# A change to a kernel

A Trainium2 kernel in Tile for eight cores. Each change is traced through the code before it is run; then its result is given, and at the end why.

## The inputs

From the reference program:

~~~python
kernel_name = 'mk_adaln_ffn_d2_seqx_r8_3965dc'
~~~

The reference program's inputs, by name, type and shape, before any split over the cores:

~~~text
x: bfloat16 [8, 128, 128]
cond_8: bfloat16 [8, 8]
L0_cond_W_base: bfloat16 [128, 128]
L0_cond_b_base: bfloat16 [128]
L0_cond_As: bfloat16 [8, 16, 128]
L0_cond_Bs: bfloat16 [8, 128, 16]
L0_ffn_router_w: bfloat16 [8, 128]
L0_ffn_w1: bfloat16 [8, 512, 128]
L0_ffn_b1: bfloat16 [8, 512]
L0_ffn_w2: bfloat16 [8, 128, 512]
L0_ffn_b2: bfloat16 [8, 128]
L1_cond_W_up: bfloat16 [8, 256, 128]
L1_cond_b_up: bfloat16 [8, 256]
L1_cond_W_gate: bfloat16 [8, 256, 128]
L1_cond_b_gate: bfloat16 [8, 256]
L1_cond_W_down: bfloat16 [8, 128, 256]
L1_cond_b_down: bfloat16 [8, 128]
L1_ffn_Wg: bfloat16 [128, 8]
L1_ffn_W1: bfloat16 [8, 128, 512]
L1_ffn_b1: bfloat16 [8, 512]
L1_ffn_W2: bfloat16 [8, 512, 128]
L1_ffn_b2: bfloat16 [8, 128]
~~~

## The kernel

This version passes the check below.

~~~python
import concourse.bass as bass
from concourse import mybir
from concourse.masks import make_identity
A = mybir.ActivationFunctionType
O = mybir.AluOpType
E = mybir.EngineType
BF = mybir.dt.bfloat16
F32 = mybir.dt.float32
ALL8 = ("core_a", "core_b", "hbm")
GROUPS = [list(range(8))]
class Late:
    def __init__(self, make, root=None, idx=None):
        self.make, self.root, self.idx, self.tile = make, root, idx, None
    def __getitem__(self, idx):
        if Late.emitting:
            return self.get()[idx]
        return Late(None, self, idx)
    def get(self):
        if self.root is not None:
            return self.root.get()[self.idx]
        if self.tile is None:
            self.tile = self.make()
        return self.tile
Late.emitting = False
def real(x):
    return x.get() if isinstance(x, Late) else x
ORDER = [
    0, 1, 2, 23, 25, 3, 4, 24, 5, 69, 26, 6, 65, 7, 27, 66, 28, 8, 9, 29, 10, 15, 11, 31, 30, 32, 70, 71, 13,
    33, 72, 16, 73, 75, 76, 74, 17, 34, 77, 14, 18, 78, 19, 35, 36, 37, 38, 39, 40, 67, 20, 102, 79, 103, 104,
    80, 81, 82, 83, 41, 84, 85, 105, 42, 93, 94, 86, 95, 106, 43, 44, 96, 97, 87, 98, 107, 99, 100, 45, 110,
    111, 88, 108, 112, 46, 113, 68, 101, 114, 90, 115, 109, 116, 89, 117, 127, 128, 129, 21, 12, 130, 47, 22,
    118, 119, 120, 131, 121, 122, 132, 48, 133, 134, 92, 135, 123, 136, 49, 137, 138, 124, 139, 141, 50, 142,
    143, 125, 149, 140, 144, 150, 126, 151, 145, 51, 152, 146, 162, 91, 52, 163, 164, 165, 147, 170, 179, 53,
    180, 181, 166, 153, 182, 171, 148, 172, 54, 221, 167, 222, 187, 183, 168, 173, 184, 223, 188, 224, 169,
    185, 189, 55, 174, 155, 190, 227, 193, 186, 194, 60, 195, 201, 228, 191, 196, 202, 203, 61, 225, 204, 207,
    197, 208, 209, 226, 210, 63, 156, 198, 157, 158, 205, 159, 160, 199, 211, 57, 256, 257, 258, 259, 200,
    212, 215, 216, 56, 217, 229, 59, 161, 213, 154, 218, 264, 214, 265, 58, 266, 267, 230, 219, 231, 176, 62,
    232, 175, 241, 177, 242, 233, 243, 64, 244, 178, 192, 235, 245, 236, 237, 206, 220, 234, 246, 238, 239,
    247, 250, 240, 249, 251, 268, 248, 252, 253, 254, 255, 269, 274, 272, 270, 260, 271, 273, 290, 275, 276,
    278, 277, 261, 280, 262, 263, 279, 283, 284, 282, 289, 281, 285, 286, 291, 287, 288, 292, 293, 294, 295,
    296, 299, 300, 297, 310, 311, 305, 301, 312, 313, 298, 315, 303, 302, 325, 326, 327, 314, 328, 304, 316,
    317, 318, 306, 307, 308, 320, 319, 321, 330, 309, 322, 355, 323, 356, 331, 357, 358, 359, 324, 360, 361,
    362, 338, 339, 334, 363, 364, 365, 329, 366, 367, 335, 368, 332, 369, 370, 371, 399, 333, 372, 373, 374,
    375, 376, 377, 378, 400, 403, 336, 337, 407, 404, 379, 380, 340, 341, 408, 342, 343, 401, 344, 345, 346,
    347, 348, 402, 349, 350, 351, 352, 381, 353, 411, 405, 406, 354, 419, 412, 415, 409, 420, 382, 383, 384,
    385, 386, 387, 388, 416, 389, 390, 391, 413, 392, 393, 394, 395, 414, 410, 396, 397, 422, 421, 423, 424,
    425, 398, 426, 427, 417, 428, 418, 429, 430, 431,
]
class Plan:
    def __init__(self):
        self.ops = []
    def op(self, eng, dur, fn, **how):
        self.ops.append(fn)
    def emit(self):
        assert sorted(ORDER) == list(range(len(self.ops)))
        for i in ORDER:
            self.ops[i]()
RELU = "AAAVAVAM"
PRE = ""
RANKS = ((0, "V", 5), (1, "V", 0), (2, "V", 5), (3, "A", 2), (4, "V", 0), (5, "A", 5), (7, "A", 0), (6, "V", 2))
HIDB = "VV"
NOUT = 2
ON_DVE = (4, 6, 7)
def input_shard_spec():
    return {"x": (ALL8, None, None), "cond_8": (ALL8, None)}
def kernel(tc, ins, outs):
    nc = tc.nc
    out = outs[0]
    ins = {k: v[tuple(slice(None) for _ in v.shape)] for k, v in ins.items()}
    with tc.sbuf_pool(name="sb", bufs=1) as P, tc.psum_pool(name="ps", bufs=1) as Q:
        def fch(t, q):
            return t[:, 256 * (q // 2) + q % 2:256 * (q // 2) + 256:2]
        def sb(name, shape, dt=BF):
            return P.tile(shape, dt, name=name)
        def ps(name, shape, bank, dt=F32):
            return Late(lambda: Q.tile(shape, dt, name=name, offset=2048 * bank))
        x_tc = sb("x_tc", [128, 128])
        wbase = sb("wbase", [128, 128])
        as_n = sb("as_n", [128, 128])
        bs_n = sb("bs_n", [128, 8, 16])
        w_er = sb("w_er", [128, 1])
        condr = sb("condr", [1, 8])
        padA = sb("padA", [128, 896])
        rw_n, b1r, b2r, bbase = padA[:, 0:128], padA[:, 128:640], padA[:, 640:768], padA[:, 768:896]
        padB = sb("padB", [128, 1152])
        B2b = sb("B2b", [128, 2, 4, 128])
        B1r, bd_r = padB[:, 0:512], padB[:, 512:640]
        bu_r, bg_r = padB[:, 640:896], padB[:, 896:1152]
        w1n = [sb(f"w1n{e}", [128, 4, 128]) for e in range(4)]
        w2n = [sb(f"w2n{e}", [128, 512]) for e in range(4)]
        wo1 = sb("wo1", [128, 2, 128])
        wo2 = sb("wo2", [128, 512])
        sd1 = sb("sd1", [128, 256])
        sd2 = sb("sd2", [128, 256])
        RW1 = sb("RW1", [128, 8, 256])
        RW2 = sb("RW2", [128, 8, 256])
        wu_n = sb("wu_n", [128, 2, 128])
        wg_n = sb("wg_n", [128, 2, 128])
        wd_n = sb("wd_n", [128, 256])
        wgs = sb("wgs", [128, 8])
        W1 = [sb(f"W1_{q}", [128, 2, 512]) for q in range(4)]
        W2 = [sb(f"W2_{q}", [128, 2, 4, 128]) for q in range(4)]
        idf = sb("idf", [128, 128], F32)
        idb = sb("idb", [128, 128])
        sel = sb("sel", [128, 8, 128])
        ones = sb("ones", [128, 128])
        LT = sb("LT", [128, 128])
        LA = sb("LA", [64, 8, 64])
        negm = sb("negm", [128, 1], F32)
        wdg = sb("wdg", [128, 2, 128], F32)
        wgd = sb("wgd", [128, 128])
        gbp = sb("gbp", [128, 128])
        warm = sb("warm", [128, 128])
        bsT = sb("bsT", [128, 128])
        weh = sb("weh", [128, 128])
        wel = sb("wel", [128, 128])
        xT = sb("xT", [128, 128])
        xch = sb("xch", [128, 128])
        xcl = sb("xcl", [128, 128])
        rwT = sb("rwT", [128, 8])
        b1c = sb("b1c", [128, 4, 8], F32)
        wT = [sb(f"wT{e}", [128, 8, 128]) for e in range(4)]
        yv = [sb(f"yv{i}", [128, 128]) for i in range(8)]
        dg = [sb(f"dg{i}", [128, 128]) for i in range(8)]
        ye = [sb(f"ye{i}", [128, 4, 128]) for i in range(2)]
        ids = sb("ids", [128, 8])
        dm = [sb(f"dm{i}", [128, 128]) for i in range(8)]
        g = sb("g", [128, 8], F32)
        gT = sb("gT", [128, 128])
        x1h = sb("x1h", [128, 128])
        x1l = sb("x1l", [128, 128])
        wuT = sb("wuT", [128, 6, 128])
        bdc = sb("bdc", [128, 1])
        hb = [sb(f"h{i}", [128, 4, 128]) for i in range(4)]
        hg = [sb(f"hg{i}", [128, 4, 128]) for i in range(8)]
        cmax = sb("cmax", [1, 8], F32)
        cidx = sb("cidx", [1, 8], mybir.dt.uint32)
        lg = sb("lg", [128, 8], F32)
        m8 = sb("m8", [128, 8], F32)
        th = sb("th", [128, 8], F32)
        ee = sb("ee", [128, 8], F32)
        em = sb("em", [128, 8], F32)
        zz = [sb(f"zz{i}", [128, 1], F32) for i in range(4)]
        sil = [sb(f"sil{j}", [128, 128], F32) for j in range(2)]
        hid = [sb(f"hid{j}", [128, 128], F32) for j in range(2)]
        hidb = [sb(f"hidb{j}", [128, 128]) for j in range(2)]
        xc1 = sb("xc1", [128, 128])
        sc = sb("sc", [128, 8], F32)
        nsc = sb("nsc", [128, 8], F32)
        G = sb("G", [128, 8], F32)
        cnt = [sb(f"cnt{e}", [128, 1], F32) for e in range(8)]
        gm = [sb(f"gm{e}", [128, 1], F32) for e in range(8)]
        ob = sb("ob", [128, 128])
        every = [sb(f"every{i}", [128 // NOUT, 1024]) for i in range(NOUT)]
        jv = [sb(f"jv{e}", [128, 1024]) for e in range(8)]
        def dummies(n, bank):
            if n:
                d = Q.tile([128, 128], F32, name="dum", offset=2048 * bank)
                for _ in range(n):
                    nc.tensor.matmul(d[:], lhsT=warm[:], rhs=warm[:], start=True, stop=True)
        plan = Plan()
        Late.emitting = False
        op = plan.op
        N1 = 0.065
        cold = [1.0]
        def mm(out, lhsT, rhs, start, stop, r, bank, n=128, w=(), f32=False, at=0.0, boost=0.0):
            def emit():
                nc.tensor.matmul(real(out), lhsT=lhsT, rhs=rhs, start=start, stop=stop, skip_group_check=True)
            op("PE", max(0.03, N1 * cold[0] * n / 128) * (4 if f32 else 1), emit, r=r, w=w, bank=bank, at=at, boost=boost)
        def tr(out, in_, ident, r, bank, n=128, at=0.0):
            op("PE", max(0.03, N1 * cold[0] * n / 128), lambda: nc.tensor.transpose(real(out), in_, ident), r=r, bank=bank, at=at)
        def act(dur, fn, r=(), w=(), bank=(), **k):
            op("ACT", dur, fn, r=r, w=w, bank=bank, **k)
        def dve(dur, fn, r=(), w=(), bank=(), **k):
            op("DVE", dur, fn, r=r, w=w, bank=bank, **k)
        def pool(dur, fn, r=(), w=(), **k):
            op("POOL", dur, fn, r=r, w=w, **k)
        V, S, T, PL = nc.vector, nc.scalar, nc.tensor, nc.gpsimd
        with tc.manual_schedule():
            V.memset(warm[:], 0.0)
            make_identity(nc, idf[:])
            V.memset(padA[:].bitcast(F32), 0.0)
            V.memset(ones[:].bitcast(F32), 0.0)
            V.memset(ones[0:1], 1.0)
            V.tensor_copy(idb[:], idf[:])
            V.memset(wo2[64:128].bitcast(F32), 0.0)
            V.memset(gbp[:].bitcast(F32), 0.0)
            V.memset(padB[:].bitcast(F32), 0.0)
            V.memset(LT[:].bitcast(F32), 0.0)
            V.memset(negm[:], -1.0)
            V.memset(negm[0:8], 0.0)
            V.memset(wdg[:], 0.0)
            V.memset(wgd[:].bitcast(F32), 0.0)
            nc.sync.dma_start(out=bs_n[:], in_=ins["L0_cond_Bs"].rearrange("e o r -> o e r"))
            S.preload_act_table_set("silu_and_others")
            S.dma_start(out=x_tc[:], in_=ins["x"][0])
            pid = S.partition_id()
            S.dma_start(out=wo1[:], in_=ins["L0_ffn_w1"][4:8].rearrange("e (h p j) c -> (e h) p j c", h=2, j=2)[bass.ds(pid, 1)].rearrange("a p j c -> p (a j) c"))
            S.dma_start(out=wo2[0:64], in_=ins["L0_ffn_w2"][4:8].rearrange("e (h c) f -> (e h) c f", h=2)[bass.ds(pid, 1)].rearrange("a c f -> c (a f)"))
            nc.sync.dma_start(out=as_n[:], in_=ins["L0_cond_As"].rearrange("e r c -> (e r) c"))
            nc.sync.dma_start(out=wbase[:], in_=ins["L0_cond_W_base"])
            PL.dma_start(out=w_er[:], in_=ins["cond_8"][0].unsqueeze(1).to_broadcast([8, 16]))
            PL.dma_start(out=condr[:], in_=ins["cond_8"])
            PL.dma_start(out=bbase[0:1], in_=ins["L0_cond_b_base"].unsqueeze(0))
            PL.dma_start(out=rw_n[0:8], in_=ins["L0_ffn_router_w"])
            PL.dma_start(out=b1r[0:8], in_=ins["L0_ffn_b1"])
            PL.dma_start(out=b2r[0:8], in_=ins["L0_ffn_b2"])
            def loads(*es):
                for e in es:
                    nc.sync.dma_start(out=w1n[e][:].rearrange("p (h j) c -> p h j c", h=2), in_=ins["L0_ffn_w1"][e].rearrange("(h p j) c -> p h j c", h=2, j=2))
                    nc.sync.dma_start(out=w2n[e][:], in_=ins["L0_ffn_w2"][e])
            loads(0, 1, 2, 3)
            share_cc = tc.collective(replica_groups=GROUPS, shared_outs=[RW1[:], RW2[:]], sems=2)
            cc1 = share_cc.__enter__()
            dummies(17, 6)
            fill = ps("fill", [128, 128], 3)
            def filler(at):
                op("PE", 0.107, lambda: nc.tensor.matmul(fill[:], lhsT=warm[:], rhs=warm[:], start=True, stop=True), bank=[3], at=at)
            for q in range(13):
                filler((2.45, 2.56, 2.67, 2.95, 3.06, 3.17, 3.28, 3.39, 3.6, 3.7, 3.8, 3.9, 4.0)[q])
            T_OWN = 4.9
            t_w = [4.45, 5.7, 6.5, 7.3]
            pool(0.52, lambda: PL.dma_start(out=wgs[:], in_=ins["L1_ffn_Wg"]), w=["wgs_"], at=4.1)
            op("Qwgs", 2.0, lambda: None, r=["wgs_"], w=["wgs"])
            pool(0.52, lambda: PL.dma_start(out=B1r[0:8], in_=ins["L1_ffn_b1"]), w=["B1r_"], at=4.1)
            op("QB1r", 2.0, lambda: None, r=["B1r_"], w=["B1r"])
            pool(0.15, lambda: PL.tensor_tensor(ids[:], idb[:, 0:8], idb[:, 8:16], O.add), w=["ids"], at=4.1)
            for q in (32, 40):
                pool(0.15, lambda q=q: PL.tensor_tensor(ids[:], ids[:], idb[:, q:q + 8], O.add), r=["ids"], w=["ids"])
            pool(0.98, lambda: PL.tensor_copy(sel[:], ids[:].unsqueeze(2).to_broadcast([128, 8, 128])), r=["ids"], w=["sel"])
            pool(0.13, lambda: PL.tensor_copy(wgd[:, 0:8], wgs[:]), r=["wgs"], w=["wgd"])
            pool(0.13, lambda: PL.tensor_copy(wgd[:, 8:16], wgs[:]), r=["wgs"], w=["wgd"])
            cold[0] = 1.65
            pt = ps("pt", [128, 256], 6, BF)
            pt2 = ps("pt2", [128, 128], 7, BF)
            tr(pt[:, 0:128], bs_n[:].rearrange("o e r -> o (e r)"), idb[:], (), [6], at=2.75)
            dve(0.19, lambda: V.tensor_scalar(bsT[:], pt[:, 0:128], w_er[:, 0:1], 2.0, O.mult, O.mult), w=["bsT"], bank=[6], at=3.15)
            tr(pt2[:], x_tc[:], idb[:], (), [7], at=2.8)
            dve(0.13, lambda: V.tensor_copy(xT[:], pt2[:]), w=["xT"], bank=[7])
            pw = ps("pw", [128, 128], 6)
            mm(pw[:], wbase[:], idb[:], True, False, (), [6], at=3.6)
            mm(pw[:], as_n[:], bsT[:], False, True, ["bsT"], [6], at=3.2)
            act(0.16, lambda: S.activation(weh[:], pw[:], A.Copy), w=["weh"], bank=[6])
            dve(0.2, lambda: V.tensor_tensor(wel[:], pw[:], weh[:], O.subtract), r=["weh"], w=["wel"], bank=[6])
            px = ps("px", [128, 128], 7)
            mm(px[:], bbase, ones[:], True, False, (), [7], at=3.65)
            mm(px[:], weh[:], xT[:], False, True, ["weh", "xT"], [7])
            act(0.16, lambda: S.activation(xch[:], px[:], A.Copy), w=["xch"], bank=[7])
            mm(px[:], wel[:], xT[:], False, True, ["wel", "xT"], [7])
            dve(0.2, lambda: V.tensor_tensor(xcl[:], px[:], xch[:], O.subtract), r=["xch"], w=["xcl"], bank=[7])
            pr = ps("pr", [128, 40], 6, BF)
            tr(pr[:, 0:8], rw_n, idb[:, 0:8], (), [6], n=8, at=4.5)
            for j in range(4):
                tr(pr[:, 8 + 8 * j:16 + 8 * j], fch(b1r, j), idb[:, 0:8], (), [6], n=8, at=4.95)
            dve(0.1, lambda: V.tensor_copy(b1c[:], pr[:, 8:40].rearrange("p (j e) -> p j e", j=4)), w=["b1c"], bank=[6])
            dve(0.07, lambda: V.tensor_copy(rwT[:], pr[:, 0:8]), w=["rwT"], bank=[6])
            def own_half():
                tp = ps("town", [128, 512], 4, BF)
                for j in range(2):
                    tr(tp[:, 128 * j:128 * j + 128], wo1[:, j], idb[:], (), [4], at=T_OWN)
                for j in range(4):
                    tr(tp[:, 256 + 64 * j:320 + 64 * j], fch(wo2, j), idb[:, 0:64], (), [4], n=64, at=T_OWN + 0.9)
                dve(0.2, lambda: V.tensor_copy(sd1[:], tp[:, 0:256]), w=["sd1"], bank=[4])
                dve(0.2, lambda: V.tensor_copy(sd2[:], tp[:, 256:512]), w=["sd2"], bank=[4])
                def share1():
                    for sem, dst, src in zip(cc1.sems, (RW1, RW2), (sd1, sd2)):
                        cc1.remote_dma_broadcast_einops(dst[:], src[:], remote_sem=sem, repeat="R p f -> S p R f")
                    for sem, dst in zip(cc1.sems, (RW1, RW2)):
                        cc1.wait_inc(sem, 16, acquire=[dst[:]])
                    share_cc.__exit__(None, None, None)
                pool(0.2, share1, r=["sd1", "sd2"], w=["shared"])
                op("Q1", 2.1, lambda: None, r=["shared"], w=["RW1"])
                pool(0.04, lambda: PL.memset(W1[0][0:1, 0, 0:2], 0.0), r=["shared"], w=["gateW"])
                op("Q1", 1.46, lambda: None, r=["RW1"], w=["RW2"])
            def transp(e):
                if e == 0:
                    ta, tb = ps("t0a", [128, 4, 128], 0, BF), ps("t0b", [128, 4, 128], 1, BF)
                    ba, bb = 0, 1
                else:
                    t = ps(f"t{e}", [128, 8, 128], e % 2, BF)
                    ta, tb, ba, bb = t[:, 0:4], t[:, 4:8], e % 2, e % 2
                for j in range(4):
                    tr(ta[:, j], w1n[e][:, j], idb[:], (), [ba], at=t_w[e])
                if e == 0:
                    dve(0.33, lambda: V.tensor_copy(wT[e][:, 0:4], ta[:]), w=["w1T0"], bank=[ba])
                for j in range(4):
                    tr(tb[:, j], fch(w2n[e], j), idb[:], (), [bb], at=t_w[e] + 0.45)
                if e == 0:
                    dve(0.33, lambda: V.tensor_copy(wT[e][:, 4:8], tb[:]), w=["w2T0"], bank=[bb])
                else:
                    dve(0.6, lambda: V.tensor_copy(wT[e][:], t[:]), w=[f"w1T{e}", f"w2T{e}"], bank=[ba])
            def up(e):
                how = RELU[e]
                if how == "M":
                    ua, ub = ps("u7a", [128, 2, 128], 1), ps("u7b", [128, 2, 128], 2)
                    uj = [ua[:, 0], ua[:, 1], ub[:, 0], ub[:, 1]]
                    bj = [1, 1, 2, 2]
                else:
                    b = (2, 3, 2, 3, 0, 3, 0, 1)[e]
                    u = ps(f"u{e}", [128, 4, 128], b)
                    uj = [u[:, j] for j in range(4)]
                    bj = [b] * 4
                pre = str(e) in PRE
                if pre:
                    for j in range(4):
                        mm(uj[j], fch(b1r, j), sel[:, e], j == 0, False, ["sel"], [bj[j]], at=4.95)
                for j in range(4):
                    if e < 4:
                        mm(uj[j], wT[e][:, j], xch[:], not pre, True, [f"w1T{e}", "xch"], [bj[j]])
                    else:
                        mm(uj[j], RW1[:, 2 * (e - 4) + j // 2, 128 * (j % 2):128 * (j % 2) + 128], xch[:], not pre, True, ["RW1", "xch"], [bj[j]])
                h = hb[e % 4]
                if pre and how == "A":
                    act(0.48, lambda: S.activation(h[:], u[:], A.Relu), w=[f"h{e % 4}.{j}" for j in range(4)], bank=[b])
                elif pre:
                    dve(0.6, lambda: V.tensor_scalar(h[:], u[:], 0.0, None, O.max), w=[f"h{e % 4}.{j}" for j in range(4)], bank=[b])
                else:
                    for j in range(4):
                        if (how == "M" and j >= 2) or how == "V":
                            dve(0.26, lambda j=j: V.tensor_scalar(h[:, j], real(uj[j]), b1c[:, j, e:e + 1], 0.0, O.add, O.max), r=["b1c"], w=[f"h{e % 4}.{j}"], bank=[bj[j]])
                        else:
                            act(0.25, lambda j=j: S.activation(h[:, j], real(uj[j]), A.Relu, bias=b1c[:, j, e:e + 1]), r=["b1c"], w=[f"h{e % 4}.{j}"], bank=[bj[j]])
            def down(e):
                b = 4 if e % 2 == 0 else 6
                y = ps(f"y{e}", [128, 128], b)
                for j in range(4):
                    if e < 4:
                        mm(y[:], hb[e % 4][:, j], wT[e][:, 4 + j], j == 0, j == 3, [f"w2T{e}", f"h{e % 4}.{j}"], [b])
                    else:
                        mm(y[:], hb[e % 4][:, j], RW2[:, 2 * (e - 4):2 * (e - 4) + 2, 64 * j:64 * j + 64], j == 0, j == 3, ["RW2", f"h{e % 4}.{j}"], [b])
                act(0.16, lambda: S.activation(yv[e][:], y[:], A.Copy), w=[f"yv{e}"], bank=[b])
            pl = ps("pl", [128, 8], 7)
            mm(pl[:], xch[:], rwT[:], True, False, ["xch", "rwT"], [7], n=8)
            mm(pl[:], xcl[:], rwT[:], False, True, ["xcl", "rwT"], [7], n=8)
            dve(0.07, lambda: V.tensor_copy(lg[:], pl[:]), w=["lg"], bank=[7])
            dve(0.08, lambda: V.max(m8[:], lg[:]), r=["lg"], w=["m8"])
            dve(0.13, lambda: V.tensor_scalar(ee[:], lg[:], m8[:, 0:1], None, O.subtract), r=["lg", "m8"], w=["ee"])
            act(0.1, lambda: S.activation(th[:], ee[:], A.Tanh, scale=0.5), r=["ee"], w=["th"])
            dve(0.07, lambda: V.tensor_scalar(ee[:], th[:], -1.0, 1.0, O.mult, O.add), r=["th"], w=["ee"])
            dve(0.12, lambda: V.reciprocal(ee[:], ee[:]), r=["ee"], w=["ee"])
            dve(0.08, lambda: V.scalar_tensor_tensor(ee[:], th[:], 1.0, ee[:], O.add, O.mult, accum_out=zz[0][:]), r=["th", "ee"], w=["ee", "z0"])
            dve(0.14, lambda: V.scalar_tensor_tensor(em[:], lg[:], m8[:, 1:2], ee[:], O.is_ge, O.mult, accum_out=zz[1][:]), r=["lg", "ee"], w=["em", "z1"])
            dve(0.07, lambda: V.scalar_tensor_tensor(zz[2][:], zz[0][:], 1e-9, zz[1][:], O.mult, O.add), r=["z0", "z1"], w=["z2"])
            dve(0.08, lambda: V.reciprocal(zz[3][:], zz[2][:]), r=["z2"], w=["z3"])
            dve(0.13, lambda: V.tensor_scalar(g[:], em[:], zz[3][:, 0:1], None, O.mult), r=["em", "z3"], w=["g"])
            pool(0.13, lambda: PL.tensor_copy(gbp[:, 0:8], g[:]), r=["g"], w=["gbp"])
            for e in range(8):
                pool(0.34, lambda e=e: PL.tensor_scalar(dg[e][:], idb[:], g[:, e:e + 1], 1.0, O.mult, O.mult), r=["g"], w=[f"dg{e}"])
            dve(0.08, lambda: V.max(cmax[:], condr[:]), w=["cmax"], at=3.45)
            dve(0.08, lambda: V.max_index(cidx[:], cmax[:], condr[:]), r=["cmax"], w=["cidx"])
            def late_loads():
                ei = nc.sync.value_load(cidx[0:1, 0:1], min_val=0, max_val=7)
                nc.sync.dma_start(out=wu_n[:], in_=ins["L1_cond_W_up"][bass.ds(ei, 1)].rearrange("a (p j) d -> p (a j) d", j=2))
                nc.sync.dma_start(out=wg_n[:], in_=ins["L1_cond_W_gate"][bass.ds(ei, 1)].rearrange("a (p j) d -> p (a j) d", j=2))
                nc.sync.dma_start(out=wd_n[:], in_=ins["L1_cond_W_down"][bass.ds(ei, 1)].rearrange("a d h -> d (a h)"))
            op("SP", 1.2, late_loads, r=["cidx"], w=["wcond"], at=5.6)
            def late_biases():
                eb = nc.sync.value_load(cidx[0:1, 0:1], min_val=0, max_val=7)
                nc.sync.dma_start(out=bu_r[0:1], in_=ins["L1_cond_b_up"][bass.ds(eb, 1)])
                nc.sync.dma_start(out=bg_r[0:1], in_=ins["L1_cond_b_gate"][bass.ds(eb, 1)])
                nc.sync.dma_start(out=bd_r[0:1], in_=ins["L1_cond_b_down"][bass.ds(eb, 1)])
            op("SP", 1.2, late_biases, r=["cidx", "wcond"], w=["bcond"])
            def expert_loads():
                for q in range(4):
                    nc.sync.dma_start(out=W1[q][:], in_=ins["L1_ffn_W1"][2 * q:2 * q + 2].rearrange("e h f -> h e f"))
                    nc.sync.dma_start(out=W2[q][:], in_=ins["L1_ffn_W2"][2 * q:2 * q + 2].rearrange("e (p j) h -> p e j h", j=4))
                nc.sync.dma_start(out=B2b[:].rearrange("p i e h -> p (i e h)"), in_=ins["L1_ffn_b2"].rearrange("e h -> (e h)").unsqueeze(0).to_broadcast([128, 1024]))
            pa = ps("pa", [128, 128], 5)
            mm(pa[:], x_tc[:], idb[:], True, False, (), [5], at=3.0)
            def comb(e):
                mm(pa[:], yv[e][:], dg[e][:], False, e == 7, [f"yv{e}", f"dg{e}"], [5])
            transp(0)
            cold[0] = 1.0
            own_half()
            op("SP", 1.0, expert_loads, r=["gateW"], w=["Wx"])
            transp(1)
            up(0)
            transp(2)
            up(1)
            down(0)
            transp(3)
            up(2)
            down(1)
            comb(0)
            t = ps("tc1", [128, 6, 128], 7, BF)
            for j in range(2):
                tr(t[:, j], wu_n[:, j], idb[:], ["wcond"], [7], at=11.1)
                tr(t[:, 2 + j], wg_n[:, j], idb[:], ["wcond"], [7], at=11.3)
                tr(t[:, 4 + j], wd_n[:, j::2], idb[:], ["wcond"], [7], at=11.5)
            dve(0.47, lambda: V.tensor_copy(wuT[:], t[:]), w=["wuT"], bank=[7])
            up(3)
            down(2)
            comb(1)
            pg = ps("pg", [128, 128], 7, BF)
            tr(pg[:], gbp[:], idb[:], ["gbp"], [7])
            dve(0.13, lambda: V.tensor_copy(gT[:], pg[:]), w=["gT"], bank=[7])
            mm(pa[:], b2r, gT[:], False, False, ["gT"], [5])
            for e in range(4, 8):
                up(e)
                down(e - 1)
                comb(e - 2)
            pd = ps("pd", [128, 3, 8], 7)
            for j in range(2):
                mm(pd[:, j], wd_n[:, j::2], wgs[:], True, True, ["wcond", "wgs"], [7], n=8, at=11.8)
            mm(pd[:, 2, 0:1], bd_r, ones[:, 0:1], True, True, ["bcond"], [7], n=1, at=12.0)
            dve(0.08, lambda: V.tensor_copy(wdg[:, :, 0:8], pd[:, 0:2]), w=["wdg"], bank=[7])
            dve(0.08, lambda: V.tensor_copy(wdg[:, :, 8:16], pd[:, 0:2]), w=["wdg"], bank=[7])
            dve(0.07, lambda: V.tensor_copy(bdc[:], pd[:, 2, 0:1]), w=["bdc"], bank=[7])
            down(7)
            comb(6)
            comb(7)
            us = {}
            def bias1(e):
                b = e if e < 4 else 7
                u = us[e] = (ps(f"v{e}", [128, 4, 128], b), b)
                for j in range(4):
                    mm(u[0][:, j], B1r[:, j::4], sel[:, e], j == 0, False, ["sel", "B1r"], [b], at=9.0)
            pu = [ps(f"pu{j}", [128, 128], (7, 6)[j]) for j in range(2)]
            pgt = ps("pgt", [128, 2, 128], 4)
            for j in range(2):
                mm(pu[j][:], bu_r[:, j::2], ones[:], True, False, ["bcond"], [(7, 6)[j]])
                mm(pgt[:, j], bg_r[:, j::2], ones[:], j == 0, False, ["bcond"], [4])
            for e in range(4):
                bias1(e)
            act(0.16, lambda: S.activation(x1h[:], pa[:], A.Copy), w=["x1h"], bank=[5])
            dve(0.2, lambda: V.tensor_tensor(x1l[:], pa[:], x1h[:], O.subtract), r=["x1h"], w=["x1l"], bank=[5])
            for q in range(2):
                for j in range(2):
                    dst, b = (pgt[:, j], 4) if q else (pu[j][:], (7, 6)[j])
                    for src, sv in (("x1h", x1h), ("x1l", x1l)):
                        mm(dst, wuT[:, 2 * q + j], sv[:], False, src == "x1l", ["wuT", src], [b])
            for j in range(2):
                act(0.16, lambda j=j: S.activation(sil[j][:], pu[j][:], A.Silu), w=[f"sil{j}", "silu"], bank=[(7, 6)[j]])
                dve(0.2, lambda j=j: V.tensor_tensor(hid[j][:], sil[j][:], pgt[:, j], O.mult), r=[f"sil{j}"], w=[f"hid{j}"], bank=[4])
            act(1.28, lambda: S.preload_act_table_set("gelu_and_others"), r=["silu"], w=["gelu"])
            bias1(4)
            for j in range(2):
                if HIDB[j] == "V":
                    dve(0.13, lambda j=j: V.tensor_copy(hidb[j][:], hid[j][:]), r=[f"hid{j}"], w=[f"hidb{j}"])
                else:
                    pool(0.2, lambda j=j: PL.tensor_copy(hidb[j][:], hid[j][:]), r=[f"hid{j}"], w=[f"hidb{j}"])
            pS = ps("pS", [128, 128], 6)
            mm(pS[:], wgd[:], bdc[:, 0:1].to_broadcast([128, 128]), True, False, ["wgd", "bdc"], [6])
            pc = ps("pc", [128, 128], 5)
            mm(pc[:], bd_r, ones[:], True, False, ["bcond"], [5])
            for j in range(2):
                mm(pS[:], wdg[:, j], hid[j][:], False, j == 1, ["wdg", f"hid{j}"], [6], f32=True)
            for j in range(2):
                mm(pc[:], wuT[:, 4 + j], hidb[j][:], False, j == 1, ["wuT", f"hidb{j}"], [5])
            dve(0.2, lambda: V.tensor_copy(LT[0:16], pS[0:16]), w=["LT"], bank=[6])
            dve(0.26, lambda: V.scalar_tensor_tensor(LT[0:16], LT[0:16], negm[0:16, 0:1], pS[0:16], O.mult, O.add), r=["LT"], w=["LT"], bank=[6])
            def gather():
                with tc.collective(replica_groups=GROUPS, shared_outs=[LA[:]], sems=1) as cc:
                    (recv,) = cc.sems
                    cc.remote_dma_broadcast_einops(LA[:], LT[0:32], remote_sem=recv, repeat="R p (h f) -> S (h p) R f", sizes=dict(h=2))
                    cc.wait_inc(recv, 16, acquire=[LA[:]])
            pool(0.2, gather, r=["LT"], w=["LAs"])
            op("Q2", 0.42, lambda: None, r=["LAs"], w=["LA"])
            act(0.16, lambda: S.activation(xc1[:], pc[:], A.Copy), r=["gelu"], w=["xc1"], bank=[5])
            yb = [ps(f"yb{i}", [128, 4, 128], 4) for i in range(2)]
            def up1(e):
                u, b = us[e]
                w = W1[e // 2][:, e % 2]
                for j in range(4):
                    mm(u[:, j], w[:, j::4], xc1[:], False, True, ["xc1"], [b])
                act(0.48, lambda: S.activation(hg[e][:], u[:], A.Gelu), r=["gelu"], w=[f"hg{e}"], bank=[b])
            def down1(e):
                y = yb[e // 4][:, e % 4]
                w = W2[e // 2][:, e % 2]
                for j in range(4):
                    mm(y, hg[e][:, j], w[:, j], e % 4 == 0 and j == 0, j == 3, [f"hg{e}"], [4])
                if e % 4 == 3:
                    i = e // 4
                    dve(0.6, lambda: V.tensor_tensor(ye[i][:], yb[i][:], B2b[:, i], O.add), w=[f"ye{i}"], bank=[4])
            po = ps("po", [128, 8], 6)
            mm(po[:], LT[:], sel[:, :, 0], True, True, ["LT", "sel"], [6], n=8)
            dve(0.07, lambda: V.tensor_copy(sc[:], po[:]), w=["sc"], bank=[6])
            pool(0.15, lambda: PL.tensor_scalar(nsc[:], sc[:], -1.0, 0.0, O.mult, O.add), r=["sc"], w=["nsc"])
            act(0.1, lambda: S.activation(G[:], sc[:], A.Tanh, scale=0.5), r=["sc", "gelu"], w=["G0"])
            pool(0.1, lambda: PL.tensor_scalar(G[:], G[:], 0.5, 0.5, O.mult, O.add), r=["G0"], w=["G"])
            def lrow(k):
                return LA[32 * k:32 * k + 32].rearrange("p r t -> p (r t)")
            def gate(e, thr):
                def go(eng):
                    eng.tensor_scalar(gm[e][:], cnt[e][:, 0:1], thr, G[:, e:e + 1], O.is_lt, O.mult)
                def dia(eng):
                    eng.tensor_scalar(dm[e][:], idb[:], gm[e][:, 0:1], 1.0, O.mult, O.mult)
                if e in ON_DVE:
                    dve(0.07, lambda: go(V), r=[f"cnt{e}", "G"], w=[f"gm{e}"])
                    if e != RANKS[-1][0]:
                        dve(0.17, lambda: dia(V), r=[f"gm{e}"], w=[f"dm{e}"])
                else:
                    pool(0.26, lambda: go(PL), r=[f"cnt{e}", "G"], w=[f"gm{e}"])
                    pool(0.34, lambda: dia(PL), r=[f"gm{e}"], w=[f"dm{e}"])
            def rank(e, how, b):
                r = ps(f"r{e}", [128, 1024], b)
                def emit():
                    for k in range(2):
                        nc.tensor.matmul(r[:, 512 * k:512 * k + 512], lhsT=sel[32 * k:32 * k + 32, e], rhs=lrow(k), start=True, stop=True)
                op("PE", 0.48, emit, r=["LA", "sel"], bank=[b, b + 1])
                if how == "V":
                    dve(1.19, lambda: V.tensor_scalar(jv[e][:], r[:], sc[:, e:e + 1], 0.0, O.is_gt, O.add, accum_out=cnt[e][:]), r=["sc"], w=[f"cnt{e}"], bank=[b, b + 1])
                    gate(e, 255.5)
                else:
                    act(1.2, lambda: S.activation(jv[e][:], r[:], A.Sign, bias=nsc[:, e:e + 1], accum_out=cnt[e][:]), r=["nsc", "gelu"], w=[f"cnt{e}"], bank=[b, b + 1])
                    gate(e, -512.0)
            def bias_up(e, b):
                u = ps(f"v{e}", [128, 4, 128], b)
                us[e] = (u, b)
                for j in range(4):
                    mm(u[:, j], B1r[:, j::4], sel[:, e], j == 0, False, ["sel", "B1r"], [b])
                up1(e)
            for e in range(5):
                up1(e)
            rank(*RANKS[0])
            rank(*RANKS[1])
            for e in range(4):
                down1(e)
            bias_up(5, 2)
            bias_up(6, 3)
            bias_up(7, 7)
            for e in range(4, 8):
                down1(e)
            for q in RANKS[2:]:
                rank(*q)
            pf = ps("pf", [128, 128], 7)
            mm(pf[:], x1h[:], idb[:], True, False, ["x1h"], [7])
            mm(pf[:], x1l[:], idb[:], False, False, ["x1l"], [7])
            es = [q[0] for q in RANKS]
            for e in es[:-1]:
                mm(pf[:], dm[e][:], ye[e // 4][:, e % 4], False, e == es[-2], [f"dm{e}", f"ye{e // 4}"], [7])
            e = es[-1]
            dve(0.26, lambda: V.scalar_tensor_tensor(ob[:], ye[e // 4][:, e % 4], gm[e][:, 0:1], pf[:], O.mult, O.add), r=[f"gm{e}", f"ye{e // 4}"], w=["ob"], bank=[7])
            Late.emitting = True
            plan.emit()
            n = 128 // NOUT
            with tc.collective(replica_groups=GROUPS, shared_outs=[t[:] for t in every], sems=NOUT) as cc:
                for i in range(NOUT):
                    cc.remote_dma_broadcast_einops(every[i][:], ob[n * i:n * i + n], remote_sem=cc.sems[i], repeat="R (a b) f -> S (R a) (b f)", sizes=dict(a=n // 8, b=8))
                for i in range(NOUT):
                    cc.wait_inc(cc.sems[i], 16, acquire=[every[i][:]])
            ov = out.rearrange("r (h a b) f -> h r a (b f)", h=NOUT, b=8)
            for i in range(NOUT):
                nc.sync.dma_start(out=ov[i], in_=every[i][:])
~~~

## The check

Each version is built for the chip and then run in the instruction-level simulator with its race detector on. The run must end, and the outputs must be finite and agree with the reference within bounds. A version can fail by a data race, a semaphore race, a deadlock, NaN or inf, wrong values, a read of memory that it has not written, or a refusal by the build. The simulator fills memory that was never written with NaN and refuses most reads of bytes that still belong to an earlier tile. Tile gives a tile its slot at its first write; tiles of one tag take their slots in the order in which the code first writes them, while other ready work may be reordered; a deadlock over slots is found when the kernel is built.

## Change 1, to the kernel above

~~~diff
--- before.py
+++ after.py
@@ -25,26 +25,25 @@
 def real(x):
     return x.get() if isinstance(x, Late) else x
 ORDER = [
-    0, 1, 2, 23, 25, 3, 4, 24, 5, 69, 26, 6, 65, 7, 27, 66, 28, 8, 9, 29, 10, 15, 11, 31, 30, 32, 70, 71, 13,
-    33, 72, 16, 73, 75, 76, 74, 17, 34, 77, 14, 18, 78, 19, 35, 36, 37, 38, 39, 40, 67, 20, 102, 79, 103, 104,
-    80, 81, 82, 83, 41, 84, 85, 105, 42, 93, 94, 86, 95, 106, 43, 44, 96, 97, 87, 98, 107, 99, 100, 45, 110,
-    111, 88, 108, 112, 46, 113, 68, 101, 114, 90, 115, 109, 116, 89, 117, 127, 128, 129, 21, 12, 130, 47, 22,
-    118, 119, 120, 131, 121, 122, 132, 48, 133, 134, 92, 135, 123, 136, 49, 137, 138, 124, 139, 141, 50, 142,
-    143, 125, 149, 140, 144, 150, 126, 151, 145, 51, 152, 146, 162, 91, 52, 163, 164, 165, 147, 170, 179, 53,
-    180, 181, 166, 153, 182, 171, 148, 172, 54, 221, 167, 222, 187, 183, 168, 173, 184, 223, 188, 224, 169,
-    185, 189, 55, 174, 155, 190, 227, 193, 186, 194, 60, 195, 201, 228, 191, 196, 202, 203, 61, 225, 204, 207,
-    197, 208, 209, 226, 210, 63, 156, 198, 157, 158, 205, 159, 160, 199, 211, 57, 256, 257, 258, 259, 200,
-    212, 215, 216, 56, 217, 229, 59, 161, 213, 154, 218, 264, 214, 265, 58, 266, 267, 230, 219, 231, 176, 62,
-    232, 175, 241, 177, 242, 233, 243, 64, 244, 178, 192, 235, 245, 236, 237, 206, 220, 234, 246, 238, 239,
-    247, 250, 240, 249, 251, 268, 248, 252, 253, 254, 255, 269, 274, 272, 270, 260, 271, 273, 290, 275, 276,
-    278, 277, 261, 280, 262, 263, 279, 283, 284, 282, 289, 281, 285, 286, 291, 287, 288, 292, 293, 294, 295,
-    296, 299, 300, 297, 310, 311, 305, 301, 312, 313, 298, 315, 303, 302, 325, 326, 327, 314, 328, 304, 316,
-    317, 318, 306, 307, 308, 320, 319, 321, 330, 309, 322, 355, 323, 356, 331, 357, 358, 359, 324, 360, 361,
-    362, 338, 339, 334, 363, 364, 365, 329, 366, 367, 335, 368, 332, 369, 370, 371, 399, 333, 372, 373, 374,
-    375, 376, 377, 378, 400, 403, 336, 337, 407, 404, 379, 380, 340, 341, 408, 342, 343, 401, 344, 345, 346,
-    347, 348, 402, 349, 350, 351, 352, 381, 353, 411, 405, 406, 354, 419, 412, 415, 409, 420, 382, 383, 384,
-    385, 386, 387, 388, 416, 389, 390, 391, 413, 392, 393, 394, 395, 414, 410, 396, 397, 422, 421, 423, 424,
-    425, 398, 426, 427, 417, 428, 418, 429, 430, 431,
+    0, 1, 2, 31, 33, 3, 4, 32, 5, 6, 34, 7, 73, 77, 35, 74, 36, 39, 8, 37, 9, 15, 10, 11, 38, 40, 78, 79, 17,
+    41, 80, 16, 21, 81, 44, 22, 83, 84, 23, 82, 85, 18, 86, 45, 19, 46, 47, 48, 42, 20, 87, 75, 110, 111, 112,
+    113, 88, 49, 89, 90, 50, 91, 101, 43, 92, 114, 93, 102, 103, 104, 105, 115, 94, 106, 51, 13, 52, 107, 95,
+    116, 108, 118, 119, 53, 120, 117, 121, 109, 76, 122, 135, 96, 136, 137, 14, 12, 98, 24, 138, 123, 97, 124,
+    54, 125, 139, 127, 55, 128, 129, 25, 126, 130, 140, 26, 56, 141, 142, 143, 131, 100, 27, 144, 145, 28,
+    146, 132, 147, 57, 149, 133, 148, 150, 151, 152, 157, 134, 158, 159, 153, 58, 160, 29, 154, 170, 171, 59,
+    30, 172, 173, 161, 99, 187, 60, 188, 155, 189, 174, 190, 178, 179, 156, 229, 61, 230, 175, 195, 191, 180,
+    176, 231, 192, 196, 232, 62, 181, 177, 193, 197, 182, 63, 163, 235, 201, 194, 202, 203, 66, 204, 233, 209,
+    210, 211, 212, 205, 68, 234, 198, 215, 216, 217, 206, 213, 218, 70, 164, 165, 199, 166, 207, 167, 219,
+    168, 72, 208, 223, 220, 224, 225, 169, 65, 237, 221, 226, 238, 222, 64, 162, 236, 69, 183, 239, 227, 184,
+    240, 67, 185, 249, 250, 241, 251, 252, 71, 243, 244, 245, 186, 200, 253, 214, 228, 246, 257, 247, 242,
+    248, 254, 255, 258, 256, 259, 260, 261, 262, 263, 265, 264, 266, 267, 268, 269, 271, 270, 280, 273, 272,
+    275, 279, 274, 281, 277, 278, 282, 283, 284, 276, 285, 286, 289, 290, 287, 310, 311, 291, 312, 313, 288,
+    315, 293, 305, 292, 306, 307, 314, 308, 294, 316, 317, 300, 295, 296, 297, 309, 298, 301, 302, 303, 325,
+    299, 350, 304, 326, 356, 351, 352, 353, 354, 329, 355, 357, 358, 359, 318, 330, 327, 320, 321, 322, 360,
+    323, 328, 378, 324, 382, 319, 379, 386, 331, 332, 383, 333, 334, 335, 336, 337, 338, 339, 340, 341, 387,
+    342, 343, 380, 344, 345, 346, 347, 348, 381, 390, 384, 398, 385, 391, 349, 394, 388, 399, 361, 362, 363,
+    364, 365, 366, 367, 395, 368, 369, 370, 392, 371, 372, 373, 374, 393, 375, 376, 401, 402, 389, 403, 404,
+    377, 405, 406, 396, 400, 407, 397, 408, 409, 410,
 ]
 class Plan:
     def __init__(self):
@@ -84,7 +83,10 @@
         rw_n, b1r, b2r, bbase = padA[:, 0:128], padA[:, 128:640], padA[:, 640:768], padA[:, 768:896]
         padB = sb("padB", [128, 1152])
         B2b = sb("B2b", [128, 2, 4, 128])
-        B1r, bd_r = padB[:, 0:512], padB[:, 512:640]
+        bd_r = padB[:, 512:640]
+        B1q = sb("B1q", [128, 128])
+        RA = [sb(f"RA{i}", [128, 4, 128]) for i in range(2)]
+        ra4 = [sb(f"ra4{i}", [128, 4]) for i in range(2)]
         bu_r, bg_r = padB[:, 640:896], padB[:, 896:1152]
         w1n = [sb(f"w1n{e}", [128, 4, 128]) for e in range(4)]
         w2n = [sb(f"w2n{e}", [128, 512]) for e in range(4)]
@@ -222,12 +224,18 @@
             t_w = [4.45, 5.7, 6.5, 7.3]
             pool(0.52, lambda: PL.dma_start(out=wgs[:], in_=ins["L1_ffn_Wg"]), w=["wgs_"], at=4.1)
             op("Qwgs", 2.0, lambda: None, r=["wgs_"], w=["wgs"])
-            pool(0.52, lambda: PL.dma_start(out=B1r[0:8], in_=ins["L1_ffn_b1"]), w=["B1r_"], at=4.1)
+            pool(0.52, lambda: PL.dma_start(out=B1q[:].rearrange("(k r) p -> k r p", k=4), in_=ins["L1_ffn_b1"].rearrange("e (j p) -> (e j) p", j=4).unsqueeze(0).to_broadcast([4, 32, 128])), w=["B1r_"], at=4.1)
             op("QB1r", 2.0, lambda: None, r=["B1r_"], w=["B1r"])
             pool(0.15, lambda: PL.tensor_tensor(ids[:], idb[:, 0:8], idb[:, 8:16], O.add), w=["ids"], at=4.1)
             for q in (32, 40):
                 pool(0.15, lambda q=q: PL.tensor_tensor(ids[:], ids[:], idb[:, q:q + 8], O.add), r=["ids"], w=["ids"])
             pool(0.98, lambda: PL.tensor_copy(sel[:], ids[:].unsqueeze(2).to_broadcast([128, 8, 128])), r=["ids"], w=["sel"])
+            for i in range(2):
+                c = 16 * i
+                pool(0.155, lambda i=i, c=c: PL.tensor_tensor(ra4[i][:], idb[:, c:c + 4], idb[:, c + 36:c + 40], O.add), w=[f"ra{i}"], at=4.1)
+                for q in (72, 108):
+                    pool(0.155, lambda i=i, c=c, q=q: PL.tensor_tensor(ra4[i][:], ra4[i][:], idb[:, c + q:c + q + 4], O.add), r=[f"ra{i}"], w=[f"ra{i}"])
+                pool(0.5, lambda i=i: PL.tensor_copy(RA[i][:], ra4[i][:].unsqueeze(2).to_broadcast([128, 4, 128])), r=[f"ra{i}"], w=[f"RA{i}"])
             pool(0.13, lambda: PL.tensor_copy(wgd[:, 0:8], wgs[:]), r=["wgs"], w=["wgd"])
             pool(0.13, lambda: PL.tensor_copy(wgd[:, 8:16], wgs[:]), r=["wgs"], w=["wgd"])
             cold[0] = 1.65
@@ -363,7 +371,7 @@
             def expert_loads():
                 for q in range(4):
                     nc.sync.dma_start(out=W1[q][:], in_=ins["L1_ffn_W1"][2 * q:2 * q + 2].rearrange("e h f -> h e f"))
-                    nc.sync.dma_start(out=W2[q][:], in_=ins["L1_ffn_W2"][2 * q:2 * q + 2].rearrange("e (p j) h -> p e j h", j=4))
+                    nc.sync.dma_start(out=W2[q][:], in_=ins["L1_ffn_W2"][2 * q:2 * q + 2].rearrange("e (j p) h -> p e j h", j=4))
                 nc.sync.dma_start(out=B2b[:].rearrange("p i e h -> p (i e h)"), in_=ins["L1_ffn_b2"].rearrange("e h -> (e h)").unsqueeze(0).to_broadcast([128, 1024]))
             pa = ps("pa", [128, 128], 5)
             mm(pa[:], x_tc[:], idb[:], True, False, (), [5], at=3.0)
@@ -410,18 +418,20 @@
             comb(6)
             comb(7)
             us = {}
-            def bias1(e):
-                b = e if e < 4 else 7
-                u = us[e] = (ps(f"v{e}", [128, 4, 128], b), b)
-                for j in range(4):
-                    mm(u[0][:, j], B1r[:, j::4], sel[:, e], j == 0, False, ["sel", "B1r"], [b], at=9.0)
+            def biases(es, banks):
+                for e, b in zip(es, banks):
+                    us[e] = (ps(f"v{e}", [128, 4, 128], b), b)
+                def emit():
+                    for e in es:
+                        k = 32 * (e % 4)
+                        nc.tensor.matmul(us[e][0].get()[:], lhsT=B1q[k:k + 32], rhs=RA[e // 4][k:k + 32], start=True, stop=False, skip_group_check=True)
+                op("PE", 0.48, emit, r=["B1r"] + [f"RA{e // 4}" for e in es], bank=banks, at=8.0)
             pu = [ps(f"pu{j}", [128, 128], (7, 6)[j]) for j in range(2)]
             pgt = ps("pgt", [128, 2, 128], 4)
             for j in range(2):
                 mm(pu[j][:], bu_r[:, j::2], ones[:], True, False, ["bcond"], [(7, 6)[j]])
                 mm(pgt[:, j], bg_r[:, j::2], ones[:], j == 0, False, ["bcond"], [4])
-            for e in range(4):
-                bias1(e)
+            biases((0, 1, 2, 3), (0, 1, 2, 3))
             act(0.16, lambda: S.activation(x1h[:], pa[:], A.Copy), w=["x1h"], bank=[5])
             dve(0.2, lambda: V.tensor_tensor(x1l[:], pa[:], x1h[:], O.subtract), r=["x1h"], w=["x1l"], bank=[5])
             for q in range(2):
@@ -433,7 +443,7 @@
                 act(0.16, lambda j=j: S.activation(sil[j][:], pu[j][:], A.Silu), w=[f"sil{j}", "silu"], bank=[(7, 6)[j]])
                 dve(0.2, lambda j=j: V.tensor_tensor(hid[j][:], sil[j][:], pgt[:, j], O.mult), r=[f"sil{j}"], w=[f"hid{j}"], bank=[4])
             act(1.28, lambda: S.preload_act_table_set("gelu_and_others"), r=["silu"], w=["gelu"])
-            bias1(4)
+            biases((4, 5), (7, 4))
             for j in range(2):
                 if HIDB[j] == "V":
                     dve(0.13, lambda j=j: V.tensor_copy(hidb[j][:], hid[j][:]), r=[f"hid{j}"], w=[f"hidb{j}"])
@@ -462,7 +472,7 @@
                 u, b = us[e]
                 w = W1[e // 2][:, e % 2]
                 for j in range(4):
-                    mm(u[:, j], w[:, j::4], xc1[:], False, True, ["xc1"], [b])
+                    mm(u[:, j], w[:, 128 * j:128 * j + 128], xc1[:], False, True, ["xc1"], [b])
                 act(0.48, lambda: S.activation(hg[e][:], u[:], A.Gelu), r=["gelu"], w=[f"hg{e}"], bank=[b])
             def down1(e):
                 y = yb[e // 4][:, e % 4]
@@ -504,21 +514,15 @@
                 else:
                     act(1.2, lambda: S.activation(jv[e][:], r[:], A.Sign, bias=nsc[:, e:e + 1], accum_out=cnt[e][:]), r=["nsc", "gelu"], w=[f"cnt{e}"], bank=[b, b + 1])
                     gate(e, -512.0)
-            def bias_up(e, b):
-                u = ps(f"v{e}", [128, 4, 128], b)
-                us[e] = (u, b)
-                for j in range(4):
-                    mm(u[:, j], B1r[:, j::4], sel[:, e], j == 0, False, ["sel", "B1r"], [b])
-                up1(e)
-            for e in range(5):
+            for e in range(6):
                 up1(e)
             rank(*RANKS[0])
             rank(*RANKS[1])
             for e in range(4):
                 down1(e)
-            bias_up(5, 2)
-            bias_up(6, 3)
-            bias_up(7, 7)
+            biases((6, 7), (2, 3))
+            up1(6)
+            up1(7)
             for e in range(4, 8):
                 down1(e)
             for q in RANKS[2:]:
~~~

### Trace

1. The hunks, in order.
   - `ORDER` becomes a permutation reaching 410 (was 431).
   - `B1r` leaves `padB`. New tiles are `B1q` [128,128], `RA0/1` [128,4,128] and `ra40/1` [128,4].
   - The b1 DMA on the Pool queue now fills `B1q`, through a 3-D view and a source broadcast over 4.
   - Eight Pool ops build `ra4` and `RA`.
   - The `W2` load goes from `(p j)` to `(j p)`.
   - `bias1` becomes `biases`: one matmul per expert with 32 rows, 512 columns, banks 0-3, then 7 and 4, then 2 and 3.
   - `up1` slices `128 * j` instead of `j::4`.
   - `bias_up` is removed. v5 moves from bank 2 to 4, v6 from 3 to 2, v7 from 7 to 3.

2. Op numbers under the new plan: fillers 0-12, wgs 13-14, B1q 15-16, ids/sel 17-20, RA0 21-24, RA1 25-28, wgd 29-30, `pt` 31. Further on: pl 51, g 63, dg 65-72, pa 77, transp(0) 78-87, own_half 88-99, expert_loads 100, up(0) 110-117, tc1 163-169, up(4) 187, up(7) 229-236, pd 243-248, comb(7) 255, pu/pgt 256-259, biases 260, x1h 261, biases(4,5) 276, gather 287, xc1 289, po 290, up1(0..5) 295-324, rank(0) 325, rank(1) 329, down1(0..3) 333-349, biases(6,7) 350, up1(6),(7) 351-360, down1(4..7) 361-377, ranks 378-400, pf 401-409, ob 410. That is 411 ops, so the largest index 410 agrees with the assertion in `emit`.

3. Is `RA` the right selector? For i=0, `c=0` adds identity columns j, 36+j, 72+j and 108+j. Row 36 is 32+4, row 72 is 64+8, row 108 is 96+12. In quadrant k the one-hot sits at local row 4k+j, which is `(e j)` for e=k. For i=1, c=16 gives rows 16, 52=32+20, 88=64+24 and 124=96+28: e=4,5,6,7. The last slice is `idb[:, 124:128]`, in bounds. `k = 32 * (e % 4)` and `RA[e // 4]` pick exactly these.

4. Is the bias matmul equal to the old sum? The output at [p, 128j+n] is B1q[k+4e+j, p], which is b1[e, 128j+p]. `up1` adds `w[:, 128 * j:128 * j + 128]`, feature 128j+p, and `W2` with `(j p)` puts feature 128j+p at partition p, slot j. All three moved together. The width is 4*128=512 fp32, one bank, and `start=True` sets every column, so the four `start=False` matmuls accumulate.

5. Are 32-row operands legal at 0, 32, 64 and 96? The Trainium skill allows tile positions at those partitions, and lhsT and rhs start at the same one. It also warns that different row tiles must not write one bank at once: here es (0,1,2,3) use banks 0,1,2,3, (4,5) banks 7,4, and (6,7) banks 2,3. No two different row tiles among them share a bank.

6. Does the order put each RA write ahead of its use? ORDER has 21, 22, 23, then 24; 25, 26, 27, 28 come in turn; 260 comes much later, 276 and 350 later still. Op 15 comes early and writes `B1q`, and Tile holds the reader on that DMA. Answered by the positions.

7. Bank reuse, early part. pr(44) in bank 6 follows 37 and 38. t1(101) in bank 1 follows 87. t2(118) in bank 0 follows 82. y0(135) in bank 4 follows 94 and 95. u2(149) follows 114-117. y1(157) follows 49 and 50. Filler 12 precedes u1(127) in bank 3. tc1(163) in bank 7 follows 53. u7a/u7b (229, 231) follow 148 and 153-156. u6(215) follows 191-194.

8. hb reuse: 235 writes h3[2] after 197 reads it, 233 after 195, 234 after 196, and 236 comes after 198. Each overwrite comes behind its old reader. combs: 65 precedes 162, 66 precedes 183, 67 precedes 200, 72 precedes 255.

9. Bank reuse, middle. pgt(257) in bank 4 follows 241. pu1(258) in bank 6 follows 253; pu0(256) in bank 7 follows 246-248. 260 needs banks 0-3: last readers 219-222, 233-236 and 205-208 are all earlier. pc(280) follows 261 and 262. pS(279) follows 273. 276 takes bank 7 after 271 and bank 4 after 272 and 274.

10. The removed `bias_up` interleaving leaves v5 in bank 4, shared with `yb0`. Can down1(0) write first? ORDER has 320-323, then 324 (the gelu read), and only later 333. v6/v7 at 350 follow 309 and 314, the reads of v2 and v3. rank(3) at 382 takes banks 2 and 3 after 355 and 360. rank(1) at 329 follows 299 and 304. pf(401) takes bank 7 after 319. yb1(361) follows 349. Ranks 378, 386, 390, 398 and 394 follow 326, 330, 379, 383 and 387. No cycle and no stale read arises.

11. Tail: 403-409 use dm0,1,2,3,4,5,7. 389 precedes 407, 393 precedes 408, 397 precedes 409, 377 precedes 407, and 400 precedes 410.

12. The B1q DMA: the destination view `(k r) p -> k r p` has a second dimension that steps whole partitions. The Trainium skill warns that an SBUF-side DMA pattern whose non-leading dimension steps partitions can build and yet mis-address, the partition coming from dim 0 only. Here k and r are adjacent, so the view is the plain 128-row tile in order and folds to [128 rows, 128]. The source, with step 0 over k, does not fold the same way. Whether the lowering folds or splits is not in the printed lines. The existing `w_er` load pairs a [128,1] destination with an [8,16] source, so the builder already reconciles unlike shapes. Read as plain indexing, all 128 rows are written once. This stays a residual risk.

13. Space: growth is 256 + 2*1024 + 2*32 bytes per partition, small. The unused `padB[:, 0:512]` is zeroed and not read.

14. Weighing: layout, selector, order and banks all agree. The riskiest new access is the B1q destination view; the nearest closing line is `out=B1q[:].rearrange("(k r) p -> k r p", k=4)`, which names every row once in order. Forecast: a pass, with a lesser chance of mis-addressed or refused B1q.

Verdict before the run: it passes the check (chance of passing: 80 in 100).

### Result

The version read memory that it had not written, or went out of bounds.

~~~text
concourse.bass_interp.WorkerFailure: Worker process crashed during simulation: 1 (exit code 1), 2 (exit code 1), 3 (exit code 1), 4 (exit code 1), 5 (exit code 1), 6 (exit code 1), 7 (exit code 1), 8 (exit code 1)
Worker 1 raised ValueError: B1q_109: access pattern [[4096, 4], [1, 4096]] at element offset 0, with 2-byte elements, spans bytes [0, 8192) of each partition, counted from the tensor's first byte there, but the tensor's bytes there are [0, 256). On trn2 a run past the end does not wrap into the next partition: it lands on whatever is allocated after the tensor in the same one. Keep the access inside the tensor, or allocate one tensor that covers the whole range
(The other workers' errors are in this exception's `raised`, and on stderr.)
~~~

## Trying a fix

Step 12 named this risk: the `(k r) p -> k r p` view of `B1q` does not fold. Its `[[4096, 4], [1, 4096]]` spans 8192 bytes per partition, 32 rows of 256, where the tensor has 256. The repair needs partitions in dim 0 alone: four DMAs, each filling one 32-row slice.

~~~diff
--- before.py
+++ after.py
@@ -225,5 +225,5 @@
             pool(0.52, lambda: PL.dma_start(out=wgs[:], in_=ins["L1_ffn_Wg"]), w=["wgs_"], at=4.1)
             op("Qwgs", 2.0, lambda: None, r=["wgs_"], w=["wgs"])
-            pool(0.52, lambda: PL.dma_start(out=B1q[:].rearrange("(k r) p -> k r p", k=4), in_=ins["L1_ffn_b1"].rearrange("e (j p) -> (e j) p", j=4).unsqueeze(0).to_broadcast([4, 32, 128])), w=["B1r_"], at=4.1)
+            pool(0.52, lambda: [PL.dma_start(out=B1q[32 * k:32 * k + 32], in_=ins["L1_ffn_b1"].rearrange("e (j p) -> (e j) p", j=4)) for k in range(4)], w=["B1r_"], at=4.1)
             op("QB1r", 2.0, lambda: None, r=["B1r_"], w=["B1r"])
             pool(0.15, lambda: PL.tensor_tensor(ids[:], idb[:, 0:8], idb[:, 8:16], O.add), w=["ids"], at=4.1)
~~~

Each destination is now a plain [32, 128] slice inside `B1q`, and each source has the same shape, so no pattern leaves its 256-byte row. The four copies fill all 128 rows once. The list stays inside one planned op, so the count of 411 and `ORDER` hold, and no space is added. The new risk is three more DMAs on the Pool queue; the larger one is a second fault in the new bias matmuls or bank order that the crash hid. Chance of passing: 87 in 100.

The patched version passed the check.

The run confirms that four plain 32-row destinations remove the refusal and that the bias matmuls behind it pass; the patched version was not run on a chip. The patch cures the fault: all 128 rows of `B1q` are still filled. It gives up the single DMA with its broadcast source, and leaves the rest of the change. In "does not fold", only k stays apart: r and p merged into `[1, 4096]`.

## Why change 1 failed

The deciding rule is in the Trainium skill's DMA page: a DMA takes its SBUF partition from dim 0 alone, and later dims walk inside it. Before the change, `B1r[0:8]` kept its partitions in dim 0.

By that page the fault is not only the simulator's: such DMAs build and run, and the data lands in unrelated SBUF bytes (measured on trn2). This kernel on a chip: not run.

The trace in hindsight. Step 12 reached the right line and the right rule and kept a residual risk, but read the view wrongly: "the view is the plain 128-row tile in order and folds to [128 rows, 128]". That k and r would merge was assumed. "Read as plain indexing, all 128 rows are written once" uses exactly the flat reading that the cited warning rejects.

Multiplying the printed shape out would have shown it: a later dim that steps 128 elements is one whole row of the tile, and has no place behind dim 0.

The comparison with `w_er` does not help either. There the [128, 1] destination keeps its partitions in dim 0 and only the source is split into [8, 16]. The patched version also keeps its destination's partitions in dim 0. Step 14 then named the offending view itself as the "closing line". Steps 3 and 4, on the selector and the layout, hold on recount.

To carry over. When a DMA's SBUF side is rearranged so that the partition axis is split, multiply out the steps: any dim after the first that steps a whole row runs along one partition instead (a destination walked through a DGE shape register is exempt). Put the blocking or broadcast on the DRAM side, or use one DMA per block.
